# A change to a kernel

A Trainium2 kernel in raw Bass. Each change is traced through the code before it is run; then its result is given, and at the end why.

## The inputs

From the reference program:

~~~python
kernel_name = 'mk_adj_resnorm_d4_adj_r2_c87d3d'
~~~

The reference program's inputs, by name, type and shape:

~~~text
x: float32 [128, 64, 384]
adj: float32 [128, 64, 64]
L0_gnn_Wq: float32 [384, 384]
L0_gnn_Wk: float32 [384, 384]
L0_gnn_Wv: float32 [384, 384]
L0_gnn_bv: float32 [384]
L0_gnn_Wo: float32 [384, 384]
L0_gnn_bo: float32 [384]
L1_gnn_Wq: float32 [384, 384]
L1_gnn_bq: float32 [384]
L1_gnn_Wk: float32 [384, 384]
L1_gnn_bk: float32 [384]
L1_gnn_Wv: float32 [384, 384]
L1_gnn_bv: float32 [384]
L1_gnn_beta: float32 []
L2_gnn_Wl: float32 [2, 384, 384]
L2_gnn_bl: float32 [2, 384]
L2_gnn_Ws: float32 [2, 384, 384]
L2_gnn_bs: float32 [2, 384]
L2_gnn_Wr: float32 [2, 384, 384]
L2_gnn_br: float32 [2, 384]
L2_gnn_ln_w: float32 [2, 384]
L2_gnn_ln_b: float32 [2, 384]
L3_gnn_Wq: float32 [384, 384]
L3_gnn_Wk: float32 [384, 384]
L3_gnn_Wv: float32 [384, 384]
L3_gnn_bv: float32 [384]
L3_gnn_Wo: float32 [384, 384]
L3_gnn_bo: float32 [384]
~~~

## The kernel

This version passes the check below. Parts that the changes do not touch are left out, as marked.

~~~python
from contextlib import ExitStack
import concourse.bass as bass
from concourse import mybir
F32 = mybir.dt.float32
F32R = mybir.dt.float32r
ALU = mybir.AluOpType
ACT = mybir.ActivationFunctionType
AX = mybir.AxisListType
P = 128
NODES = 64
D = 384
KT = D // P
HEADS = 12
PAIRS = HEADS // 2
GPU = P // NODES
UNITS = 4
ROWS = P * UNITS
LN_EPS = 1e-5
LN_EPS_INNER = 1e-12
HEAD_STEP = 84
MASKED = -9000000000000000.0
SPLIT = ((0, 0), (1, 0), (0, 1))
def counted(value):
    return not isinstance(value, int) or value > 0
def inside(index, count):
    return not isinstance(index, int) or 0 <= index < count
def over_groups(eng, groups, group, peeled=1):
    pairs = groups // 2
    for par in range(2):
        group(par, 0, par)
    with eng.Fori(1, pairs - peeled) as pair:
        for par in range(2):
            group(pair * 2 + par, pair, par)
    for pair in range(pairs - peeled, pairs):
        for par in range(2):
            group(pair * 2 + par, pair, par)
def spread(src):
    return src.rearrange("(i k c) (a f) -> i a c k f", k=4 * UNITS, c=32, a=4)
def blocks(raw):
    return raw[:, :, :].rearrange("p t n -> p (t n)").rearrange("p (k f) -> p k f", f=D // 4)
class Shared:
    def __init__(self, nc, ctx, first_mat, first_rows):
        def sb(name, shape, dt=F32):
            return ctx.enter_context(nc.sbuf_tensor(name, shape, dt))
# ... lines 45 to 53 left out
        self.W = [sb(f"w{m}", [P, 2, KT, D], F32R) for m in range(4)]
        self.xa = [sb(f"xa{b}", [P, 4 * UNITS, D // 4]) for b in range(2)]
        self.xF = [sb(f"xF{b}", [P, KT, ROWS]) for b in range(2)]
        self.yo = [sb(f"yo{b}", [P, D]) for b in range(2)]
        self.s_out = [nc.alloc_semaphore(f"s_out{b}") for b in range(2)]
        self.xT = [sb(f"xT{b}", [P, 2, KT, ROWS], F32R) for b in range(2)]
        self.s_xa = [nc.alloc_semaphore(f"s_xa{b}") for b in range(2)]
        self.dve_turn, self.act_x, self.low_x, self.dve_wt, self.act_w, self.dve_w = (
            nc.alloc_semaphore(x) for x in ("dve_turn", "act_x", "low_x", "dve_wt", "act_w", "dve_w"))
        self.s_raw = [nc.alloc_semaphore(f"s_raw{m}") for m in range(4)]
        self.c_v2 = nc.alloc_semaphore("c_v2")
        self.loads = [0] * 4
        c_const = nc.alloc_semaphore("c_const")
        c_heads = nc.alloc_semaphore("c_heads")
        with nc.Block() as block:
            def first(queue, parts):
                for j in parts:
                    queue.dma_start(self.xa[0][32 * j:32 * j + 32, :, :], spread(first_rows)[0, j]).then_inc(self.s_xa[0], 16)
                self.load_matrix(queue, 0, first_mat, True, parts)
            @block.sync
            def _(sp):
                first(sp, (0, 1))
            @block.scalar
            def _(act):
                first(act, (2, 3))
            @block.gpsimd
            def _(pool):
                nc.gpsimd.memset(self.ones[:, :], 1.0).then_inc(c_const, 1)
                nc.gpsimd.memset(self.mhalf[:, :], -0.5).then_inc(c_const, 1)
                nc.gpsimd.memset(self.minus[:, :], -1.0).then_inc(c_const, 1)
                nc.gpsimd.memset(self.epst[:, :], LN_EPS).then_inc(c_const, 1)
                nc.gpsimd.memset(self.epsi[:, :], LN_EPS_INNER).then_inc(c_const, 1)
                pool.wait_ge(c_const, 5)
                nc.gpsimd.affine_select(out=self.ident[:, :], in_=self.ones[:, :], compare_op=ALU.is_equal, fill=0.0,
                                        base=0, pattern=[[-1, P]], channel_multiplier=1).then_inc(c_const, 1)
                nc.gpsimd.memset(self.even_odd[:, :], 0.0).then_inc(c_heads, 1)
                pool.wait_ge(c_heads, 1)
                for head in range(4):
                    nc.gpsimd.memset(self.even_odd[32 * head:32 * head + 32, head % 2:head % 2 + 1], 1.0).then_inc(c_heads, 1)
    def load_matrix(self, queue, m, mat, turned, parts=range(4)):
        if m == 3:
            queue.dma_start(self.raw[m][:, :, :], mat.rearrange("(t p) n -> p t n", p=P)).then_inc(self.s_raw[m], 16)
            self.loads[m] += 16
            return
        for a in parts:
            q = slice(32 * a, 32 * a + 32)
            if turned:
                part = mat.rearrange("(k c) (a f) -> a c k f", c=32, a=4)[a]
                queue.dma_start(blocks(self.raw[m])[q, :, :], part).then_inc(self.s_raw[m], 16)
            else:
                part = mat.rearrange("(a t r) n -> a r t n", a=4, r=32)[a]
                queue.dma_start(self.raw[m][q, :, :], part).then_inc(self.s_raw[m], 16)
            self.loads[m] += 16
    def load(self, sp, mats, turned, free=None):
        for m, mat in enumerate(mats):
            if free:
                free(m)
            self.load_matrix(sp, m, mat, turned)
class Feed:
    def __init__(self, k, src, mats, turned, W, turned_before, tiles_turned, tiles_split):
        self.k, self.src_x, self.mats, self.turned, self.W = k, spread(src), mats, turned, W
        self.rows_base, self.w_base, self.wt_base = KT * 16 * k, 3 * KT * k, 3 * KT * turned_before
        self.tiles_turned, self.tiles_split = tiles_turned, tiles_split
class Pass:
    def __init__(self, nc, ctx, tag):
        self.nc, self.ctx, self.tag, self.sems = nc, ctx, tag, []
    def sb(self, name, shape, dt=F32):
        return self.ctx.enter_context(self.nc.sbuf_tensor(f"{self.tag}_{name}", shape, dt))
    def ps(self, name, shape):
        return self.ctx.enter_context(self.nc.psum_tensor(f"{self.tag}_{name}", shape, F32))
    def sem(self, name):
        self.sems.append(self.nc.alloc_semaphore(f"{self.tag}_{name}"))
        return self.sems[-1]
def attention_pass(nc, tag, src, dst, adj, me, row_bias_cols, scale, wo, bv, bo, beta, edge_factor, groups,
                   shared, nxt):
    units = groups * UNITS
# ... lines 130 to 132 left out
    with ExitStack() as ctx:
        a = Pass(nc, ctx, tag)
        W = me.W
# ... lines 136 to 159 left out
        xr = [a.sb(f"xr{b}", [P, D]) for b in range(2)]
        res = [a.sb(f"res{b}", [P, D]) for b in range(2)]
        ln = [a.sb(f"ln{b}", [P, 12]) for b in range(2)]
        yo, s_out = shared.yo, shared.s_out
        out_base = 16 * (units // 2) * me.k
        ps_s = a.ps("ps_s", [P, 2 * 512])
        logits = ps_s[:, 8:8 + HEADS * HEAD_STEP].rearrange("p (h x) -> p h x", x=HEAD_STEP)
        ps_t = a.ps("ps_t", [P, 2 * 512])
        ps_o = a.ps("ps_o", [P, 512])
        ps_y = a.ps("ps_y", [P, 512])
# ... lines 170 to 172 left out
        pe_wo, act_wo, dve_wo = a.sem("pe_wo"), a.sem("act_wo"), a.sem("dve_wo")
# ... lines 174 to 183 left out
        pool_sub, pool_p, pool_ve, pool_rs, pool_v, pool_xr, pool_res = (
            a.sem(x) for x in ("pool_sub", "pool_p", "pool_ve", "pool_rs", "pool_v", "pool_xr", "pool_res"))
        n_small = 2 + (bo is not None) + (2 if row_bias_cols else 0) + (beta is not None)
        steps = 3 * KT
        AHEAD = (("q", 0), ("q", 1), ("q", 2), ("k", 0), ("k", 1), ("k", 2), ("v", 0), ("v", 1), ("v", 2), ("v", 3))
        BETWEEN = (((), (0,), (1,)), ((), (2,), (3,)), ((4,), (5,), (6,)), ((7,), (8,), (9,)))
        BANKS = (0, 1) * 5 if wo else (0, 1, 2, 0, 1, 2, 0, 1, 2, 1)
        def exists(i):
            return inside(i + 1, groups)
        def bank_of(pos):
            return (*ps_p, ps_y)[BANKS[pos]]
        def user_before(i, pos):
            bank = BANKS[pos]
            while True:
                pos -= 1
                if pos < 0:
                    i, pos = i - 1, pos + len(AHEAD)
                if BANKS[pos] == bank:
                    return i, AHEAD[pos]
        def w_bank(step):
            return (ps_s, ps_t)[step % 2][:, step % 4 // 2 * 512:step % 4 // 2 * 512 + 512]
        def next_bank(step):
            return (*ps_p, ps_y)[step % 3][:, :]
        def has_rows(g):
            return inside(g, groups + (2 if nxt else 0))
        block = ctx.enter_context(nc.Block())
        @block.sync
        def _(sp):
            def rows_in(g, gpar):
                if not has_rows(g):
                    return
                if counted(rb + KT * (g - 1)):
                    sp.wait_ge(dve_turn, rb + KT * (g - 1))
                for j in range(4):
                    part = nxt.src_x[g - groups, j] if isinstance(g, int) and g >= groups else me.src_x[g, j]
                    sp.dma_start(xa[gpar][32 * j:32 * j + 32, :, :], part).then_inc(s_xa[gpar], 16)
            for b in range(2):
                if out_base:
                    sp.wait_ge(s_out[b], out_base)
            if me.k == 0:
                shared.load_matrix(sp, 1, me.mats[1], True)
                rows_in(1, 1)
                shared.load_matrix(sp, 3, me.mats[3], False)
            sp.wait_ge(c_zero, 1)
            for odd in range(2):
                heads = bv.rearrange("(a h o d) -> a h o d", a=1, o=2, d=32)[:, :, odd, :]
                sp.dma_start(bvs[64 * odd:64 * odd + 64, :, 32 * odd:32 * odd + 32],
                             heads.to_broadcast([64, PAIRS, 32])).then_inc(s_small, 16)
# ... lines 232 to 241 left out
            def rows(n, i, s):
                if inside(n, units):
                    if counted(n - 1):
                        sp.wait_ge(dve_res if wo else pool_res, n - 1)
                    sp.dma_start(xr[s % 2][:, :], src_u[i, s]).then_inc(s_xr[s % 2], 16)
            def store(n, i, s):
                if inside(n, units):
                    sp.wait_ge(ready_y, n + 1)
                    sp.dma_start(dst_u[i, s], yo[s % 2][:, :]).then_inc(s_out[s % 2], 16)
            def group(i, pair, par):
                for s in range(UNITS):
                    n = i * UNITS + s
                    if s == 0 and inside(i + 1, groups):
                        if counted((i - 1) * UNITS + UNITS):
                            sp.wait_ge(dve_sc, (i - 1) * UNITS + UNITS)
                        sp.dma_start(edge[1 - par][:, :, :], adj_g[i + 1]).then_inc(s_edge[1 - par], 16)
                    if s == 2:
                        rows_in(i + 4, par)
                    rows(n - 1, *((i, s - 1) if s else (i - 1, UNITS - 1)))
                    store(n - 3, *((i, s - 3) if s == 3 else (i - 1, s + 1)))
            rows_in(2, 0)
            rows_in(3, 1)
            over_groups(sp, groups, group, 2)
            rows(units - 1, groups - 1, 3)
            store(units - 3, groups - 1, 1)
            store(units - 2, groups - 1, 2)
            store(units - 1, groups - 1, 3)
            if nxt is None:
                for b in range(2):
                    sp.wait_ge(s_out[b], out_base + 16 * (units // 2))
        @block.gpsimd
        def _(pool):
            def rstd(n, b):
                if inside(n, units):
                    pool.wait_ge(dve_mv, n + 1)
                    nc.gpsimd.tensor_tensor(ln[b][:, 8:9], ln[b][:, 7:8], epst[:, :], ALU.add).then_inc(pool_ve, 1)
                    pool.wait_ge(pool_ve, n + 1)
                    nc.gpsimd.tensor_tensor(ln[b][:, 9:10], ln[b][:, 8:9], mhalf[:, :], ALU.pow).then_inc(pool_rs, 1)
            def value_bias(n, par, s):
                pool.wait_ge(act_v, n + 1)
                got = v2[par][:, GPU * s:GPU * s + GPU, :, :]
                nc.gpsimd.tensor_tensor(got, got, bvs[:, :, :].unsqueeze(1).to_broadcast([P, GPU, PAIRS, 64]),
                                        ALU.add).then_inc(pool_v, 1)
            def output_bias(n, count, b):
                if not inside(n, units) or bo is None:
                    return
                pool.wait_ge(s_xr[b], 16 * (count + 1))
                nc.gpsimd.tensor_tensor(xr[b][:, :], xr[b][:, :], bos[:, :], ALU.add).then_inc(pool_xr, 1)
            def add_rows(n, count, b):
                if not inside(n, units):
                    return
                pool.wait_ge(s_xr[b], 16 * (count + 1))
                pool.wait_ge(dve_o, n + 1)
                if counted(n - 1):
                    pool.wait_ge(ready_y, n - 1)
                nc.gpsimd.tensor_tensor(res[b][:, :], scaled[b][:, :], xr[b][:, :], ALU.add).then_inc(pool_res, 1)
            def rows_low(g, gpar, t):
                if not has_rows(g) or isinstance(g, int) and KT * g + t < me.tiles_split:
                    return
                pool.wait_ge(act_x, rb + KT * g + t + 1)
                nc.gpsimd.tensor_tensor(xT[gpar][:, 1, t, :], xF[gpar][:, t, :], xT[gpar][:, 0, t, :].bitcast(F32),
                                        ALU.subtract).then_inc(low_x, 1)
# ... lines 304 to 336 left out
                else:
                    add_rows(n, n // 2, n % 2)
                rstd(n - 1, 1 - n % 2)
            rstd(units - 1, 1)
        @block.tensor
        def _(pe):
            def output_weights():
                pe.wait_ge(s_raw[3], loaded[3])
                for t in range(KT):
                    if t == 2:
                        pe.wait_ge(dve_wo, 1)
                    for o in range(KT):
                        last = nc.tensor.transpose((ps_o, ps_y)[t % 2][:, o * P:(o + 1) * P],
                                                   raw[3][:, o, t * P:(t + 1) * P], ident[:, :])
                    last.then_inc(pe_wo, 1)
            def ahead(i, par, pos):
                if not exists(i):
                    return
                bank = bank_of(pos)
                at, (kind, o) = user_before(i, pos)
                if kind == "v":
                    if counted(UNITS * (at + 1) + o + 1):
                        pe.wait_ge(act_v, UNITS * (at + 1) + o + 1)
                else:
                    if counted(6 * (at + 1) + (3 if kind == "k" else 0) + o + 1):
                        pe.wait_ge(act_qk, 6 * (at + 1) + (3 if kind == "k" else 0) + o + 1)
                kind, o = AHEAD[pos]
                pe.wait_ge(act_x, rb + KT * (i + 2))
                pe.wait_ge(low_x, rb + KT * (i + 2))
                rows = xT[1 - par]
                if kind == "v":
                    for c, (l, r) in enumerate(SPLIT):
                        for t in range(KT):
                            last = nc.tensor.matmul(bank[:, :D], rows[:, l, t, o * P:(o + 1) * P], W[2][:, r, t, :],
                                                    start=c + t == 0, stop=c == 2 and t == KT - 1)
                else:
                    m = "qk".index(kind)
                    for c, (l, r) in enumerate(SPLIT):
                        for t in range(KT):
                            last = nc.tensor.matmul(bank[:, :], W[m][:, l, t, o * P:(o + 1) * P], rows[:, r, t, :],
                                                    start=c + t == 0, stop=c == 2 and t == KT - 1)
                last.then_inc(pe_p, 1)
            def scores_may(n, i, s):
                if not inside(n, units):
                    return
                if s == 0:
                    pe.wait_ge(act_qk, 6 * (i + 1))
                if counted(n):
                    pe.wait_ge(dve_sc, n)
            def scores(n, par, s):
                for t in range(KT):
                    for g in range(GPU):
                        for r in range(2):
                            c, q = s * P + g * NODES, slice(64 * r, 64 * r + 64)
                            h = PAIRS * r + 2 * t
                            last = nc.tensor.matmul(logits[g * NODES:(g + 1) * NODES, h:h + 2, :NODES],
                                                    qT[par][q, t, c:c + NODES], k2[par][q, t, :, c:c + NODES],
                                                    start=True, stop=True)
                last.then_inc(pe_s, 1)
            def probs_T(n, b):
                if not inside(n, units):
                    return
                pe.wait_ge(pool_p if wo else act_e, n + 1)
                for h in range(PAIRS):
                    if h in (0, 4):
                        if counted(2 * n - 1 + (h == 4)):
                            pe.wait_ge(act_pT, 2 * n - 1 + (h == 4))
                    last = nc.tensor.transpose(ps_t[:, h * P:(h + 1) * P], pr[b][:, 2 * h:2 * h + 2, :], ident[:, :])
                    if h in (3, 5):
                        last.then_inc(pe_t, 1)
            def values(n, par, s):
                if not inside(n, units):
                    return
                pe.wait_ge(act_pT, 2 * (n + 1))
                pe.wait_ge(pool_v, n + 1)
                if wo:
                    if counted(n):
                        pe.wait_ge(act_o, n)
                    else:
                        pe.wait_ge(dve_wo, KT)
                if counted(n):
                    pe.wait_ge(dve_o, n)
                for t in range(KT):
                    for r in range(2):
                        for g in range(GPU):
# ... lines 422 to 427 left out
                            last = nc.tensor.matmul(ps_o[64 * r:64 * r + 64, t * P + g * NODES:t * P + (g + 1) * NODES],
                                                    v2[par][:, GPU * s + g, 2 * t + r, :],
                                                    pT[s % 2][:, KT * r + t, g * NODES:(g + 1) * NODES],
                                                    start=True, stop=True)
                last.then_inc(pe_o, 1)
            def output(n, b):
                if not inside(n, units) or not wo:
                    return
                pe.wait_ge(act_o, n + 1)
                if counted(n):
                    pe.wait_ge(dve_res, n)
                pe.wait_ge(dve_o, n + 1)
                for c, (l, r) in enumerate(SPLIT):
                    for t in range(KT):
                        last = nc.tensor.matmul(ps_y[:, :D], oT[b][:, l, t, :], W[3][:, r, t, :],
                                                start=c + t == 0, stop=c == 2 and t == KT - 1)
                last.then_inc(pe_y, 1)
# ... lines 445 to 452 left out
            def fill(i, par, s, c):
                for pos in BETWEEN[s][c]:
                    ahead(i, par, pos)
# ... lines 456 to 478 left out
        def _(act):
            def weight_high(feed, step, bank):
                m, t = divmod(step, KT)
                if feed.turned:
                    act.wait_ge(dve_wt, feed.wt_base + step + 1)
                else:
                    act.wait_ge(s_raw[m], (loaded if feed is me else shared.loads)[m])
                got = bank[:, :D] if feed.turned else raw[m][:, t, :]
                nc.scalar.activation(feed.W[m][:, 0, t, :], got, ACT.Copy).then_inc(act_w, 1)
            def output_weight_high(t):
                act.wait_ge(pe_wo, t + 1)
                nc.scalar.activation(W[3][:, 0, t, :], (ps_o, ps_y)[t % 2][:, :D], ACT.Copy).then_inc(act_wo, 1)
            def rows_high(g, gpar, t):
                if not has_rows(g) or isinstance(g, int) and KT * g + t < me.tiles_split:
                    return
                act.wait_ge(dve_turn, rb + KT * g + t + 1)
                if counted(g - 1):
                    act.wait_ge(pe_p, 10 * (g - 1))
                nc.scalar.activation(xT[gpar][:, 0, t, :], xF[gpar][:, t, :], ACT.Copy).then_inc(act_x, 1)
            def taken(g, gpar, idx, bank):
                act.wait_ge(pe_p, 10 * g + idx + 1)
# ... lines 500 to 528 left out
            def ahead(i, par, pos):
                if exists(i):
                    kind, o = AHEAD[pos]
                    taken(i + 1, 1 - par, {"q": 0, "k": 3, "v": 6}[kind] + o, bank_of(pos))
            def fill(i, par, s, c):
                for pos in BETWEEN[s][c]:
                    ahead(i, par, pos)
# ... lines 536 to 554 left out
            def probs_T(n, b):
                if not inside(n, units):
                    return
                for half, (lo, hi) in enumerate(((0, 4), (4, 6))):
                    act.wait_ge(pe_t, 2 * n + half + 1)
                    if counted(n - 1):
                        act.wait_ge(pe_o, n - 1)
                    nc.scalar.activation(pT[b][:, lo:hi, :], ps_t[:, lo * P:hi * P].rearrange("p (h q) -> p h q", q=P),
                                         ACT.Copy).then_inc(act_pT, 1)
            def exp(n, b):
                act.wait_ge(pool_sub, n + 1)
                nc.scalar.activation(pr[b][:, :, :], pr[b][:, :, :], ACT.Exp).then_inc(act_e, 1)
            def values(n, b):
                if not inside(n, units) or not wo:
                    return
                act.wait_ge(pe_o, n + 1)
                if counted(n - 1):
                    act.wait_ge(pe_y, n - 1)
                if counted(n - 1):
                    act.wait_ge(dve_o, n - 1)
                nc.scalar.activation(oT[b][:, 0, :, :], ps_o[:, :D].rearrange("p (t q) -> p t q", q=P),
                                     ACT.Copy).then_inc(act_o, 1)
            def normed(n, count, b):
                if not inside(n, units) or not wo:
                    return
                act.wait_ge(dve_mv, n + 1)
                nc.scalar.activation(ln[b][:, 10:11], ln[b][:, 6:7], ACT.Copy, scale=-1.0).then_inc(act_nm, 1)
                act.wait_ge(pool_rs, n + 1)
                act.wait_ge(act_nm, 2 * n + 1)
                nc.scalar.activation(ln[b][:, 11:12], ln[b][:, 10:11], ACT.Copy, scale=ln[b][:, 9:10]).then_inc(act_nm, 1)
                act.wait_ge(act_nm, 2 * n + 2)
                if counted(out_base + 16 * count):
                    act.wait_ge(s_out[b], out_base + 16 * count)
                nc.scalar.activation(yo[b][:, :], res[b][:, :], ACT.Identity, bias=ln[b][:, 11:12],
                                     scale=ln[b][:, 9:10]).then_inc(ready_y, 1)
# ... lines 590 to 617 left out
        def _(dve):
            nc.vector.memset(bvs[:, :, :], 0.0).then_inc(c_zero, 1)
            def weight_turned(feed, step, bank, banks):
                m, t = divmod(step, KT)
                if not feed.turned:
                    return
                dve.wait_ge(s_raw[m], (loaded if feed is me else shared.loads)[m])
                if step >= banks:
                    dve.wait_ge(dve_w, feed.w_base + step - banks + 1)
                nc.vector.transpose(bank[:, :D], blocks(raw[m])[:, :, 32 * t:32 * t + 32]).then_inc(dve_wt, 1)
            def weight_low(feed, step, bank):
                m, t = divmod(step, KT)
                dve.wait_ge(act_w, feed.w_base + step + 1)
                got = bank[:, :D] if feed.turned else raw[m][:, t, :]
                nc.vector.tensor_tensor(feed.W[m][:, 1, t, :], got, feed.W[m][:, 0, t, :].bitcast(F32),
                                        ALU.subtract).then_inc(dve_w, 1)
            def output_weight_low(t):
                dve.wait_ge(act_wo, t + 1)
                nc.vector.tensor_tensor(W[3][:, 1, t, :], (ps_o, ps_y)[t % 2][:, :D], W[3][:, 0, t, :].bitcast(F32),
                                        ALU.subtract).then_inc(dve_wo, 1)
            def rows_turned(g, gpar, t):
                if not has_rows(g) or isinstance(g, int) and KT * g + t < me.tiles_turned:
                    return
                dve.wait_ge(s_xa[gpar], 64 * (8 * me.k + gpair(g, gpar) + 1))
                if counted(rb + KT * (g - 2) + t + 1):
                    dve.wait_ge(act_x, rb + KT * (g - 2) + t + 1)
                    dve.wait_ge(low_x, rb + KT * (g - 2) + t + 1)
                nc.vector.transpose(xF[gpar][:, t, :], xa[gpar][:, :, 32 * t:32 * t + 32]).then_inc(dve_turn, 1)
            def gpair(g, gpar):
                return g // 2 if isinstance(g, int) else pi[0] + 1
            pi = [0]
            def edges(g, pair, gpar):
                if not inside(g, groups):
                    return
                dve.wait_ge(s_edge[gpar], 16 * (pair + 1))
                if beta is not None:
                    dve.wait_ge(dve_bias, g)
                    nc.vector.tensor_scalar(off[:, :, :], edge[gpar][:, :, :], 0.0, MASKED, ALU.is_le, ALU.mult).then_inc(dve_off, 1)
                    dve.wait_ge(dve_off, g + 1)
                    nc.vector.scalar_tensor_tensor(out=sbias[gpar][:, :, :], in0=edge[gpar][:, :, :], scalar=betas[:, 0:1],
                                                   in1=off[:, :, :], op0=ALU.mult, op1=ALU.add).then_inc(dve_bias, 1)
                else:
                    nc.vector.tensor_scalar(sbias[gpar][:, :, :], edge[gpar][:, :, :], edge_factor, 0.0, ALU.mult, ALU.add).then_inc(dve_bias, 1)
            def softmax_max(n, par, s):
                b = s % 2
# ... lines 663 to 674 left out
            def softmax_min(n, s):
                b = s % 2
                if wo:
                    nc.vector.tensor_reduce(st[b][:, 1, :], sc[b][:, :, :], AX.X, ALU.min).then_inc(dve_mn, 1)
# ... lines 679 to 729 left out
            def normed(n, count, b):
                if not inside(n, units) or wo:
                    return
                dve.wait_ge(pool_rs, n + 1)
                dve.wait_ge(dve_mv, n + 1)
                if counted(out_base + 16 * count):
                    dve.wait_ge(s_out[b], out_base + 16 * count)
                nc.vector.tensor_scalar(yo[b][:, :], res[b][:, :], ln[b][:, 6:7], ln[b][:, 9:10], ALU.subtract,
                                        ALU.mult).then_inc(ready_y, 1)
# ... lines 739 to 791 left out
def digcn_pass(nc, tag, dst, adj, me, row_biases, ln_scale, ln_shift, residual_src, groups, shared, nxt):
    units = groups * UNITS
    LEFT, RIGHT, SELF = range(3)
    adj_g = adj.rearrange("(i u p) k -> i p u k", u=UNITS, p=P)
    dst_n = dst.rearrange("(n p) d -> n p d", p=P)
    ends = residual_src is not None
    if ends:
        res_u = residual_src.rearrange("(i u p) d -> i u p d", u=UNITS, p=P)
    with ExitStack() as ctx:
        a = Pass(nc, ctx, tag)
        W = me.W
# ... lines 803 to 809 left out
        after = a.sb("after", [P, P])
        before = a.sb("before", [P, P])
# ... lines 812 to 824 left out
        aT = [a.sb(f"aT{b}", [P, UNITS, P]) for b in range(2)]
        hlr = [a.sb(f"hlr{b}", [P, GPU, D]) for b in range(2)]
        hs = [a.sb(f"hs{b}", [P, D]) for b in range(2)]
        c0 = [a.sb(f"c0{b}", [P, D]) for b in range(2)]
        c1 = [a.sb(f"c1{b}", [P, D]) for b in range(2)]
        c2 = [a.sb(f"c2{b}", [P, D]) for b in range(2)]
        ln = [a.sb(f"ln{b}", [P, 22]) for b in range(2)]
        xr = [a.sb(f"xr{b}", [P, D]) for b in range(2)]
        c3 = [a.sb(f"c3{b}", [P, D]) for b in range(2)]
        yo, s_out = shared.yo, shared.s_out
        out_base = 16 * (units // 2) * me.k
        ps_h = [a.ps(f"ps_h{m}", [P, 512]) for m in range(3)]
        ps_c = a.ps("ps_c", [P, 512])
        ps_u = a.ps("ps_u", [P, 512])
        ps_a = a.ps("ps_a", [P, 512])
        products_all = ps_u[:, :UNITS * NODES].rearrange("p (u c) -> p u c", u=UNITS)
        ps_gain = a.ps("ps_gain", [P, 512])
        ps_shift = a.ps("ps_shift", [P, 512])
        held = ps_gain[:, D:].rearrange("p (j c) -> p j c", j=2)
# ... lines 844 to 847 left out
        act_h, act_e, act_a, act_z, act_y = (
            a.sem(x) for x in ("act_h", "act_e", "act_a", "act_z", "act_y"))
# ... lines 850 to 852 left out
        dve_c, dve_bn, dve_mv, dve_g, dve_o, dve_bn2, dve_mv2 = (
            a.sem(x) for x in ("dve_c", "dve_bn", "dve_mv", "dve_g", "dve_o", "dve_bn2", "dve_mv2"))
        pool_h, pool_d, pool_pick, pool_ve, pool_rs, pool_res, pool_ve2, pool_rs2, pool_nb2 = (
            a.sem(x) for x in ("pool_h", "pool_d", "pool_pick", "pool_ve", "pool_rs", "pool_res", "pool_ve2", "pool_rs2",
                               "pool_nb2"))
# ... lines 858 to 862 left out
        def has_rows(g):
            return inside(g, groups + 2)
        UNIT_OF_STEP = (3, 4, 5, *range(units - 8, units - 2))
        def steps_at(i, s, later):
            if not isinstance(i, int):
                return ()
            return tuple(j for j, n in enumerate(UNIT_OF_STEP) if n + later == i * UNITS + s)
        block = ctx.enter_context(nc.Block())
        @block.sync
        def _(sp):
            def rows_in(g, gpar):
                if not has_rows(g):
                    return
                sp.wait_ge(dve_turn, rb + KT * (g - 1))
                for j in range(4):
                    part = nxt.src_x[g - groups, j] if isinstance(g, int) and g >= groups else me.src_x[g, j]
                    sp.dma_start(xa[gpar][32 * j:32 * j + 32, :, :], part).then_inc(s_xa[gpar], 16)
            sp.dma_start(edge[0][:, :, :], adj_g[0]).then_inc(s_edge[0], 16)
            for b in range(2):
                sp.wait_ge(s_out[b], out_base)
            sp.dma_start(own[:, :], row_biases[SELF].to_broadcast([P, D])).then_inc(s_small, 16)
            for g in range(GPU):
                for m in (LEFT, RIGHT):
                    half = (g + m) % 2
                    sp.dma_start(sides[half * NODES:(half + 1) * NODES, g, :],
                                 row_biases[m].to_broadcast([NODES, D])).then_inc(s_small, 16)
            sp.dma_start(wt[0][:, :], ln_scale.to_broadcast([P, D])).then_inc(s_small, 16)
            sp.dma_start(wt[1][:, :], ln_shift.to_broadcast([P, D])).then_inc(s_small, 16)
            rows_in(2, 0)
            shared.load(sp, nxt.mats, nxt.turned)
            def rows(n, i, s):
                if inside(n, units):
                    if counted(n - 1):
                        sp.wait_ge(pool_res, n - 1)
                    sp.dma_start(xr[s % 2][:, :], res_u[i, s]).then_inc(s_xr[s % 2], 16)
            def store(n, s):
                if inside(n, units):
                    sp.wait_ge(act_y, n + 1)
                    sp.dma_start(dst_n[n], yo[s % 2][:, :]).then_inc(s_out[s % 2], 16)
            def group(i, pair, par):
                for s in range(UNITS):
                    n = i * UNITS + s
                    if s == 1 and inside(i + 1, groups):
                        if counted(i):
                            sp.wait_ge(pool_d, i)
                        sp.dma_start(edge[1 - par][:, :, :], adj_g[i + 1]).then_inc(s_edge[1 - par], 16)
                    if s == 1:
                        rows_in(i + 3, 1 - par)
                    if ends:
                        rows(n - 1, *((i, s - 1) if s else (i - 1, UNITS - 1)))
                    store(n - 4, s)
            over_groups(sp, groups, group, 2)
            if ends:
                rows(units - 1, groups - 1, 3)
            store(units - 4, 0)
            store(units - 3, 1)
            store(units - 2, 2)
            store(units - 1, 3)
        @block.gpsimd
        def _(pool):
# ... lines 923 to 949 left out
            def gpair(g, gpar):
                return g // 2 if isinstance(g, int) else pi[0] + (1 if gpar == 0 else 0)
            pi = [0]
            def rstd(n, b, eps, at, ready, ve, rs):
                if inside(n, units):
                    pool.wait_ge(ready, n + 1)
                    nc.gpsimd.tensor_tensor(ln[b][:, at + 2:at + 3], ln[b][:, at + 1:at + 2], eps[:, :], ALU.add).then_inc(ve, 1)
                    pool.wait_ge(ve, n + 1)
                    nc.gpsimd.tensor_tensor(ln[b][:, at + 3:at + 4], ln[b][:, at + 2:at + 3], mhalf[:, :], ALU.pow).then_inc(rs, 1)
            def outer_norm(n, b):
                if inside(n, units) and ends:
                    rstd(n, b, epst, 17, dve_mv2, pool_ve2, pool_rs2)
                    nc.gpsimd.tensor_tensor(ln[b][:, 21:22], ln[b][:, 17:18], minus[:, :], ALU.mult).then_inc(pool_nb2, 1)
                    pool.wait_ge(pool_rs2, n + 1)
                    pool.wait_ge(pool_nb2, 2 * n + 1)
                    nc.gpsimd.tensor_tensor(ln[b][:, 21:22], ln[b][:, 21:22], ln[b][:, 20:21], ALU.mult).then_inc(pool_nb2, 1)
            def inner_norm(n, b):
                rstd(n, b, epsi, 6, dve_mv, pool_ve, pool_rs)
            def add_rows(n, count, b):
                if inside(n, units) and ends:
                    pool.wait_ge(s_xr[b], 16 * (count + 1))
                    pool.wait_ge(act_z, n + 1)
                    nc.gpsimd.tensor_tensor(c3[b][:, :], c3[b][:, :], xr[b][:, :], ALU.add).then_inc(pool_res, 1)
            def rows_low(g, gpar, tiles=range(KT)):
                if not has_rows(g):
                    return
                for t in tiles:
                    if isinstance(g, int) and KT * g + t < me.tiles_split:
                        continue
                    pool.wait_ge(act_x, rb + KT * g + t + 1)
                    nc.gpsimd.tensor_tensor(hT[gpar][:, 1, t, :], hF[gpar][:, t, :], hT[gpar][:, 0, t, :].bitcast(F32),
                                            ALU.subtract).then_inc(pool_x, 1)
            def side_biases(n, b):
                pool.wait_ge(act_h, taken * n + 2)
                pool.wait_ge(s_small, 16 * n_small)
                nc.gpsimd.tensor_tensor(hlr[b][:, :, :], hlr[b][:, :, :], sides[:, :, :], ALU.add).then_inc(pool_h, 1)
            rows_low(0, 0)
            for step in range(1, 3):
# ... lines 988 to 1005 left out
                        attention(i + 1, 1 - par, 2)
            over_groups(pool, groups, group)
            outer_norm(units - 4, 0)
            add_rows(units - 3, units // 2 - 2, 1)
            inner_norm(units - 1, 1)
            add_rows(units - 2, units // 2 - 1, 0)
            outer_norm(units - 3, 1)
            add_rows(units - 1, units // 2 - 1, 1)
            outer_norm(units - 2, 0)
            outer_norm(units - 1, 1)
        @block.tensor
        def _(pe):
            def products(g, gpar):
                if not inside(g, groups):
                    return
                pe.wait_ge(dve_turn, rb + KT * (g + 1))
                if counted(g):
                    pe.wait_ge(dve_u, g)
                for u in range(UNITS):
                    for t in range(KT):
                        for b in range(GPU):
                            q = slice(u * P + b * NODES, u * P + (b + 1) * NODES)
                            last = nc.tensor.matmul(ps_u[b * NODES:(b + 1) * NODES, u * NODES:(u + 1) * NODES],
                                                    hF[gpar][:, t, q], hF[gpar][:, t, q], start=t == 0, stop=t == KT - 1)
                last.then_inc(pe_u, 1)
            def attention_T(g):
                if not inside(g, groups):
                    return
                pe.wait_ge(dve_wide, g + 1)
                if counted(g):
                    pe.wait_ge(act_a, g)
                for u in range(UNITS):
                    last = nc.tensor.transpose(ps_a[:, u * P:(u + 1) * P], wide[:, u, :, :], ident[:, :])
                last.then_inc(pe_a, 1)
            def project(n, i, gpar, s, m):
                if s == 0 and m == LEFT:
# ... lines 1042 to 1055 left out
            def context(n, gpar, s):
                if not inside(n, units):
                    return
                pe.wait_ge(pool_h, n + 1)
                if counted(ga[0]):
                    pe.wait_ge(act_a, ga[0])
                if counted(n):
                    pe.wait_ge(dve_c, n)
                for g in range(GPU):
                    q = slice(g * NODES, (g + 1) * NODES)
                    last = nc.tensor.matmul(ps_c[q, :D], aT[gpar][:, s, q], hlr[s % 2][:, g, :], start=True, stop=True)
                last.then_inc(pe_c, 1)
# ... lines 1068 to 1088 left out
        def _(act):
            def weight_high(step):
                m, t = divmod(step, KT)
                act.wait_ge(dve_wt, nxt.wt_base + step + 1)
                nc.scalar.activation(nxt.W[m][:, 0, t, :], wt[step % 3][:, :], ACT.Copy).then_inc(act_w, 1)
            def rows_high(g, gpar, t):
                if not has_rows(g) or isinstance(g, int) and KT * g + t < me.tiles_split:
                    return
                act.wait_ge(dve_turn, rb + KT * g + t + 1)
                if counted(g - 1):
                    act.wait_ge(pe_h, 3 * UNITS * (g - 1))
                nc.scalar.activation(hT[gpar][:, 0, t, :], hF[gpar][:, t, :], ACT.Copy).then_inc(act_x, 1)
            def attention(g, gpar, step):
                if not inside(g, groups):
                    return
                if step == 1:
                    act.wait_ge(dve_u, g + 1)
                    if counted(g):
                        act.wait_ge(pool_d, g)
                    nc.scalar.activation(u2[:, :, :], u1[:, :, :], ACT.Exp, scale=float(D) ** -0.5).then_inc(act_e, 1)
                else:
                    act.wait_ge(pe_a, g + 1)
                    nc.scalar.activation(aT[gpar][:, :, :], ps_a[:, :].rearrange("p (u q) -> p u q", u=UNITS),
                                         ACT.Copy).then_inc(act_a, 1)
            def left_right(n, b, m):
                act.wait_ge(pe_h, 3 * n + m + 1)
                if counted(n - 1):
                    act.wait_ge(pe_c, n - 1)
                for g in range(GPU):
                    half = (g + m) % 2
                    i = nc.scalar.activation(hlr[b][half * NODES:(half + 1) * NODES, g, :],
                                             ps_h[m][g * NODES:(g + 1) * NODES, :D], ACT.Copy)
                i.then_inc(act_h, 1)
            def relu(n, count, b):
                if not inside(n, units):
                    return
                act.wait_ge(dve_o, n + 1)
                if ends:
                    if counted(n - 1):
                        act.wait_ge(act_y, n - 1)
                    nc.scalar.activation(c3[b][:, :], c2[b][:, :], ACT.Relu).then_inc(act_z, 1)
                else:
                    if counted(out_base + 16 * count):
                        act.wait_ge(s_out[b], out_base + 16 * count)
                    nc.scalar.activation(yo[b][:, :], c2[b][:, :], ACT.Relu).then_inc(act_y, 1)
            def normed(n, count, b):
                if inside(n, units) and ends:
                    act.wait_ge(pool_nb2, 2 * (n + 1))
                    if counted(out_base + 16 * count):
                        act.wait_ge(s_out[b], out_base + 16 * count)
                    nc.scalar.activation(yo[b][:, :], c3[b][:, :], ACT.Identity, bias=ln[b][:, 21:22],
                                         scale=ln[b][:, 20:21]).then_inc(act_y, 1)
            for t in range(KT):
                rows_high(0, 0, t)
            attention(0, 0, 1)
            def group(i, pair, par):
                for s in range(UNITS):
                    n, b = i * UNITS + s, s % 2
                    left_right(n, b, LEFT)
                    if s == 0:
# ... lines 1149 to 1155 left out
                    for step in steps_at(i, s, 1):
                        weight_high(step)
                    normed(n - 4, pair * 4 + 2 * par + s // 2 - 2, b)
                    relu(n - 2, pair * 4 + 2 * par + s // 2 - 1, b)
                    if s == 0:
                        attention(i, par, 2)
            over_groups(act, groups, group)
            normed(units - 4, units // 2 - 2, 0)
            relu(units - 2, units // 2 - 1, 0)
            normed(units - 3, units // 2 - 2, 1)
            relu(units - 1, units // 2 - 1, 1)
            for n in (units - 2, units - 1):
                normed(n, units // 2 - 1, n % 2)
        @block.vector
        def _(dve):
            def weight_turned(step):
                m, t = divmod(step, KT)
                dve.wait_ge(s_raw[m], shared.loads[m])
                if step >= 3:
                    dve.wait_ge(dve_w, nxt.w_base + step - 2)
                nc.vector.transpose(wt[step % 3][:, :], blocks(raw[m])[:, :, 32 * t:32 * t + 32]).then_inc(dve_wt, 1)
            def weight_low(step):
                m, t = divmod(step, KT)
                dve.wait_ge(act_w, nxt.w_base + step + 1)
                nc.vector.tensor_tensor(nxt.W[m][:, 1, t, :], wt[step % 3][:, :], nxt.W[m][:, 0, t, :].bitcast(F32),
                                        ALU.subtract).then_inc(dve_w, 1)
            def rows_turned(g, gpar, t):
                if not has_rows(g) or isinstance(g, int) and KT * g + t < me.tiles_turned:
                    return
                dve.wait_ge(s_xa[gpar], 64 * (8 * me.k + gpair(g, gpar) + 1))
                if counted(g - 1):
                    dve.wait_ge(pe_u, g - 1)
                dve.wait_ge(act_x, rb + KT * (g - 2) + t + 1)
                dve.wait_ge(pool_x, rb + KT * (g - 2) + t + 1)
                nc.vector.transpose(hF[gpar][:, t, :], xa[gpar][:, :, 32 * t:32 * t + 32]).then_inc(dve_turn, 1)
            def gpair(g, gpar):
                return g // 2 if isinstance(g, int) else pi[0] + 1
# ... lines 1193 to 1230 left out
            def itself(n, b):
                if not inside(n, units):
                    return
                dve.wait_ge(pe_h, 3 * n + 3)
                nc.vector.tensor_tensor(hs[b][:, :], ps_h[SELF][:, :D], own[:, :], ALU.add).then_inc(dve_s, 1)
            def context(n, g, gpar, s):
                if not inside(n, units):
# ... lines 1238 to 1242 left out
                nc.vector.scalar_tensor_tensor(out=c0[b][:, :], in0=hs[b][:, :], scalar=diag[gpar][:, s:s + 1],
                                               in1=ps_c[:, :D], op0=ALU.mult, op1=ALU.add).then_inc(dve_c, 1)
                dve.wait_ge(dve_c, n + 1)
                nc.vector.bn_stats(ln[b][:, 0:6], c0[b][:, :]).then_inc(dve_bn, 1)
                dve.wait_ge(s_small, 16)
                dve.wait_ge(dve_bn, n + 1)
                nc.vector.bn_aggr(ln[b][:, 6:8], ln[b][:, 0:6]).then_inc(dve_mv, 1)
            def inner_norm(n, b):
                if not inside(n, units):
                    return
                dve.wait_ge(dve_mv, n + 1)
                nc.vector.scalar_tensor_tensor(out=c1[b][:, :], in0=c0[b][:, :], scalar=ln[b][:, 6:7], in1=ps_gain[:, :D],
                                               op0=ALU.subtract, op1=ALU.mult).then_inc(dve_g, 1)
                dve.wait_ge(dve_g, n + 1)
                dve.wait_ge(pool_rs, n + 1)
                if counted(n - 1):
                    dve.wait_ge(act_z if ends else act_y, n - 1)
                nc.vector.scalar_tensor_tensor(out=c2[b][:, :], in0=c1[b][:, :], scalar=ln[b][:, 9:10], in1=ps_shift[:, :D],
                                               op0=ALU.mult, op1=ALU.add).then_inc(dve_o, 1)
            def outer_stats(n, b):
                if not inside(n, units) or not ends:
                    return
                dve.wait_ge(pool_res, n + 1)
                nc.vector.bn_stats(ln[b][:, 11:17], c3[b][:, :]).then_inc(dve_bn2, 1)
                dve.wait_ge(s_small, 16)
                dve.wait_ge(dve_bn2, n + 1)
                nc.vector.bn_aggr(ln[b][:, 17:19], ln[b][:, 11:17]).then_inc(dve_mv2, 1)
            dve.wait_ge(c_mask, masks)
            nc.vector.tensor_copy(held, halves[:, :, :]).then_inc(c_held, 1)
            dve.wait_ge(c_held, 1)
            for step in range(5):
                attention(0, 0, step)
            dve.wait_ge(s_small, 16 * n_small)
# ... lines 1276 to 1311 left out
def graph_layers(nc, ins, out):
    def flat(name):
        return ins[name].rearrange("b n d -> (b n) d")
    x, adj = flat("x"), flat("adj")
    groups = x.shape[0] // ROWS
    kept = [nc.dram_tensor(f"rows{k}", (x.shape[0], D), F32, kind="Internal").ap() for k in range(4)]
# ... lines 1318 to 1334 left out
    feeds[3].W = [between.enter_context(nc.sbuf_tensor(f"second{m}", [P, 2, KT, D], F32R)) for m in range(3)]
# ... lines 1336 to 1343 left out
_INS = (["x", "adj"] + [f"L0_gnn_{k}" for k in ("Wq", "Wk", "Wv", "bv", "Wo", "bo")]
# ... lines 1345 to 1347 left out
def kernel(**inputs):
# ... lines 1349 to 1353 left out
    for name in _INS:
# ... lines 1355 to 1358 left out
        ins[name] = nc.dram_tensor(f"in_{name}", a.shape, mybir.dt.from_np(a.dtype), kind="ExternalInput").ap()
    out = nc.dram_tensor("out", tuple(inputs["x"].shape), F32, kind="ExternalOutput").ap()
# ... lines 1361 to 1363 left out
~~~

## The check

Each version is built for the chip and then run in the instruction-level simulator with its race detector on. The run must end, and the outputs must be finite and agree with the reference within bounds. A version can fail by a data race, a semaphore race, a deadlock, NaN or inf, wrong values, a read of memory that it has not written, or a refusal by the build. The simulator fills memory that was never written with NaN and refuses most reads of bytes that still belong to an earlier tile.

## Change 1, to the kernel above

~~~diff
--- before.py
+++ after.py
@@ -217,9 +217,6 @@
                 for j in range(4):
                     part = nxt.src_x[g - groups, j] if isinstance(g, int) and g >= groups else me.src_x[g, j]
                     sp.dma_start(xa[gpar][32 * j:32 * j + 32, :, :], part).then_inc(s_xa[gpar], 16)
-            for b in range(2):
-                if out_base:
-                    sp.wait_ge(s_out[b], out_base)
             if me.k == 0:
                 shared.load_matrix(sp, 1, me.mats[1], True)
                 rows_in(1, 1)
@@ -259,6 +256,9 @@
                         rows_in(i + 4, par)
                     rows(n - 1, *((i, s - 1) if s else (i - 1, UNITS - 1)))
                     store(n - 3, *((i, s - 3) if s == 3 else (i - 1, s + 1)))
+            for b in range(2):
+                if out_base:
+                    sp.wait_ge(s_out[b], out_base)
             rows_in(2, 0)
             rows_in(3, 1)
             over_groups(sp, groups, group, 2)
@@ -343,10 +343,8 @@
             def output_weights():
                 pe.wait_ge(s_raw[3], loaded[3])
                 for t in range(KT):
-                    if t == 2:
-                        pe.wait_ge(dve_wo, 1)
                     for o in range(KT):
-                        last = nc.tensor.transpose((ps_o, ps_y)[t % 2][:, o * P:(o + 1) * P],
+                        last = nc.tensor.transpose((ps_o, ps_y, ps_t)[t][:, o * P:(o + 1) * P],
                                                    raw[3][:, o, t * P:(t + 1) * P], ident[:, :])
                     last.then_inc(pe_wo, 1)
             def ahead(i, par, pos):
@@ -397,6 +395,8 @@
                 if not inside(n, units):
                     return
                 pe.wait_ge(pool_p if wo else act_e, n + 1)
+                if wo and isinstance(n, int) and n == 0:
+                    pe.wait_ge(dve_wo, KT)
                 for h in range(PAIRS):
                     if h in (0, 4):
                         if counted(2 * n - 1 + (h == 4)):
@@ -487,7 +487,7 @@
                 nc.scalar.activation(feed.W[m][:, 0, t, :], got, ACT.Copy).then_inc(act_w, 1)
             def output_weight_high(t):
                 act.wait_ge(pe_wo, t + 1)
-                nc.scalar.activation(W[3][:, 0, t, :], (ps_o, ps_y)[t % 2][:, :D], ACT.Copy).then_inc(act_wo, 1)
+                nc.scalar.activation(W[3][:, 0, t, :], (ps_o, ps_y, ps_t)[t][:, :D], ACT.Copy).then_inc(act_wo, 1)
             def rows_high(g, gpar, t):
                 if not has_rows(g) or isinstance(g, int) and KT * g + t < me.tiles_split:
                     return
@@ -633,7 +633,7 @@
                                         ALU.subtract).then_inc(dve_w, 1)
             def output_weight_low(t):
                 dve.wait_ge(act_wo, t + 1)
-                nc.vector.tensor_tensor(W[3][:, 1, t, :], (ps_o, ps_y)[t % 2][:, :D], W[3][:, 0, t, :].bitcast(F32),
+                nc.vector.tensor_tensor(W[3][:, 1, t, :], (ps_o, ps_y, ps_t)[t][:, :D], W[3][:, 0, t, :].bitcast(F32),
                                         ALU.subtract).then_inc(dve_wo, 1)
             def rows_turned(g, gpar, t):
                 if not has_rows(g) or isinstance(g, int) and KT * g + t < me.tiles_turned:
@@ -831,6 +831,8 @@
         ln = [a.sb(f"ln{b}", [P, 22]) for b in range(2)]
         xr = [a.sb(f"xr{b}", [P, D]) for b in range(2)]
         c3 = [a.sb(f"c3{b}", [P, D]) for b in range(2)]
+        def outer(n, b):
+            return c1[b] if isinstance(n, int) and n == units - 1 else c3[b]
         yo, s_out = shared.yo, shared.s_out
         out_base = 16 * (units // 2) * me.k
         ps_h = [a.ps(f"ps_h{m}", [P, 512]) for m in range(3)]
@@ -878,8 +880,6 @@
                     part = nxt.src_x[g - groups, j] if isinstance(g, int) and g >= groups else me.src_x[g, j]
                     sp.dma_start(xa[gpar][32 * j:32 * j + 32, :, :], part).then_inc(s_xa[gpar], 16)
             sp.dma_start(edge[0][:, :, :], adj_g[0]).then_inc(s_edge[0], 16)
-            for b in range(2):
-                sp.wait_ge(s_out[b], out_base)
             sp.dma_start(own[:, :], row_biases[SELF].to_broadcast([P, D])).then_inc(s_small, 16)
             for g in range(GPU):
                 for m in (LEFT, RIGHT):
@@ -888,6 +888,8 @@
                                  row_biases[m].to_broadcast([NODES, D])).then_inc(s_small, 16)
             sp.dma_start(wt[0][:, :], ln_scale.to_broadcast([P, D])).then_inc(s_small, 16)
             sp.dma_start(wt[1][:, :], ln_shift.to_broadcast([P, D])).then_inc(s_small, 16)
+            for b in range(2):
+                sp.wait_ge(s_out[b], out_base)
             rows_in(2, 0)
             shared.load(sp, nxt.mats, nxt.turned)
             def rows(n, i, s):
@@ -969,7 +971,7 @@
                 if inside(n, units) and ends:
                     pool.wait_ge(s_xr[b], 16 * (count + 1))
                     pool.wait_ge(act_z, n + 1)
-                    nc.gpsimd.tensor_tensor(c3[b][:, :], c3[b][:, :], xr[b][:, :], ALU.add).then_inc(pool_res, 1)
+                    nc.gpsimd.tensor_tensor(outer(n, b)[:, :], outer(n, b)[:, :], xr[b][:, :], ALU.add).then_inc(pool_res, 1)
             def rows_low(g, gpar, tiles=range(KT)):
                 if not has_rows(g):
                     return
@@ -1124,9 +1126,9 @@
                     return
                 act.wait_ge(dve_o, n + 1)
                 if ends:
-                    if counted(n - 1):
+                    if counted(n - 1) and outer(n, b) is c3[b]:
                         act.wait_ge(act_y, n - 1)
-                    nc.scalar.activation(c3[b][:, :], c2[b][:, :], ACT.Relu).then_inc(act_z, 1)
+                    nc.scalar.activation(outer(n, b)[:, :], c2[b][:, :], ACT.Relu).then_inc(act_z, 1)
                 else:
                     if counted(out_base + 16 * count):
                         act.wait_ge(s_out[b], out_base + 16 * count)
@@ -1136,7 +1138,7 @@
                     act.wait_ge(pool_nb2, 2 * (n + 1))
                     if counted(out_base + 16 * count):
                         act.wait_ge(s_out[b], out_base + 16 * count)
-                    nc.scalar.activation(yo[b][:, :], c3[b][:, :], ACT.Identity, bias=ln[b][:, 21:22],
+                    nc.scalar.activation(yo[b][:, :], outer(n, b)[:, :], ACT.Identity, bias=ln[b][:, 21:22],
                                          scale=ln[b][:, 20:21]).then_inc(act_y, 1)
             for t in range(KT):
                 rows_high(0, 0, t)
@@ -1162,8 +1164,8 @@
             over_groups(act, groups, group)
             normed(units - 4, units // 2 - 2, 0)
             relu(units - 2, units // 2 - 1, 0)
+            relu(units - 1, units // 2 - 1, 1)
             normed(units - 3, units // 2 - 2, 1)
-            relu(units - 1, units // 2 - 1, 1)
             for n in (units - 2, units - 1):
                 normed(n, units // 2 - 1, n % 2)
         @block.vector
@@ -1263,7 +1265,7 @@
                 if not inside(n, units) or not ends:
                     return
                 dve.wait_ge(pool_res, n + 1)
-                nc.vector.bn_stats(ln[b][:, 11:17], c3[b][:, :]).then_inc(dve_bn2, 1)
+                nc.vector.bn_stats(ln[b][:, 11:17], outer(n, b)[:, :]).then_inc(dve_bn2, 1)
                 dve.wait_ge(s_small, 16)
                 dve.wait_ge(dve_bn2, n + 1)
                 nc.vector.bn_aggr(ln[b][:, 17:19], ln[b][:, 11:17]).then_inc(dve_mv2, 1)
~~~

### Trace

1. The hunks in order.
 - (a) `attention_pass` sync queue: the waits on `s_out[b]` for `out_base` move from before the small loads to just before `rows_in(2, 0)`.
 - (b) `output_weights`: turn t=2 goes to `ps_t` instead of `ps_o`, and `pe.wait_ge(dve_wo, 1)` is dropped.
 - (c) `probs_T` on the tensor queue: new wait on `dve_wo` for KT at n == 0.
 - (d), (e) The ACT and DVE readers of the turned Wo use the same third bank.
 - (f) `digcn_pass`: `outer(n, b)` gives `c1[b]` for unit units-1, else `c3[b]`.
 - (g) digcn sync queue: the `s_out` waits move after the bias and scale loads.
 - (h) `add_rows`, `relu`, `normed` and `outer_stats` use `outer`; `relu` drops its `act_y` wait for the last unit.
 - (i) ACT tail: `relu(units - 1, ...)` moves before `normed(units - 3, ...)`.

2. Hunk (a). Do DMAs that now run earlier need the previous pass's stores? For k=0 `out_base` is 0, so nothing changes there. For k>0 the printed load is `bvs`, an input read, guarded by `c_zero`. Stores read `yo`, which belongs to `Shared`, so these loads overwrite no bytes a store still reads. DRAM rows are read by `rows_in(2, 0)` and by `rows(0, ...)` inside the first group; both follow the moved waits. Lines 232 to 241 are left out. The printed part closes.

3. Hunk (g). `edge[0]` was already loaded ahead of the waits. `own`, `sides` and `wt` take inputs, and the first DRAM row read, `rows_in(2, 0)`, still follows the waits. No cycle arises, because `s_out` is raised by stores already issued.

4. Hunks (b), (d), (e). With KT=3, t picks `ps_o`, `ps_y`, `ps_t`, columns 0 to 383: one bank of 512 fp32 each. Writer and readers agree: PE raises `pe_wo`, ACT waits `t + 1` and raises `act_wo`, DVE waits that and raises `dve_wo`. With three distinct banks the dropped wait for reuse of `ps_o` is not needed for that reuse.
 `ps_t` has another user: `w_bank(step)` returns its first bank at step % 4 == 1, so steps 1 and 5 of 9. Does PE reach t=2 after those are consumed? The call site of `output_weights` and the tensor prologue lie in left-out lines, so this stays open and is not counted.

5. Hunk (c). `probs_T(0)` is the first attention write of `ps_t`, and `dve_wo >= 3` covers the DVE read of t=2, which itself follows the ACT read. Group 0 is peeled, so n is a Python int and the wait is emitted. `values(0)` already waited for `dve_wo` KT, so the wait only moves earlier. A cycle would need ACT or DVE to handle Wo after its share of unit 0's transposed probabilities; those call positions are left out.

6. Hunks (f) and (h), the buffer `c1[1]` at units-1 (odd, so b=1). `relu(units-1)` writes it after `act.wait_ge(dve_o, n + 1)`, that is `dve_o >= units`. The DVE instruction raising that value is the last reader of `c1[1]`. No later unit writes it. `add_rows` waits `act_z >= units`, `outer_stats` waits `pool_res >= units`, and `normed` waits `pool_nb2`. The data buffer is ordered, and dropping the `act_y` wait is sound for it, since `c3[1]` stays with units-3.

7. Hunk (i), progress. The new ACT tail is normed(U-4), relu(U-2), relu(U-1), normed(U-3), normed(U-2), normed(U-1). relu(U-2) waits `act_y >= U-3`, met by normed(U-4). relu(U-1) needs `dve_o` U, so `inner_norm(U-1)`, which needs `pool_rs` U and `act_z >= U-2`; the latter is relu(U-3) in the last group. Pool's `inner_norm(units - 1, 1)` is preceded by `outer_norm(U-4)` and `add_rows(U-3)`, neither needing normed(U-3). No printed line closes a cycle.

8. Hunk (i), other bytes. What did the old order protect besides `c3[1]`? normed(U-3) reads `bias=ln[b][:, 21:22], scale=ln[b][:, 20:21]` with b=1. Pool's `outer_norm(units - 1, 1)` writes `ln[1]` columns 19 and 20 through `rstd` with at=17, and column 21 through the two multiplies. So Pool overwrites the scale and bias that normed(U-3) reads.

9. Which wait holds Pool back? `outer_norm` has no wait on `act_y`. Its waits are `dve_mv2 >= U`, `pool_ve2`, `pool_rs2` and `pool_nb2`. Following `dve_mv2` U back: `outer_stats(U-1)` waits `pool_res >= U`; `add_rows(U-1)` waits `act_z >= U`, raised by relu(U-1).
 Before the change relu(U-1) came after normed(U-3) and waited `act_y >= n - 1 = U-2`, which is exactly normed(U-3) complete. The chain act_y → act_z → pool_res → dve_mv2 therefore protected `ln[1]` too. After the change relu(U-1) is ahead of normed(U-3) and carries no such wait, so `act_z` U says nothing about it.

10. Other routes from normed(U-3) to Pool. `s_xr` for unit U-1: `rows(units - 1, ...)` waits `pool_res >= U-2` and precedes the four tail stores; the last store in the loop is unit U-5, needing only `act_y >= U-4`. `outer_norm(U-3)` runs before normed(U-3) and cannot follow it. `outer_norm(U-2)` follows `dve_mv2` U-1, which rests on `act_z` U-1, also before normed(U-3). The printed DVE `inner_norm` waits `act_z` when `ends`, not `act_y`. The DVE tail is left out; the printed helpers carry no `act_y` wait for an `ends` pass. The Trainium skill's overview page states that engines run in parallel and are ordered only through semaphores, so the ACT read and the Pool writes of `ln[1][:, 20:22]` are unordered.

11. Weighing. The open `ps_t` and placement questions rest on unseen lines. The certain fault is the missing order between normed(U-3) reading `ln[1]` columns 20 and 21 and `outer_norm(U-1)` rewriting them, in the pass with `ends`. Pool's long dependency chain may leave the values right in time, but nothing orders the accesses. The forecast is a data race reported on `ln1` in the last units of the digcn pass.

Verdict before the run: it fails with a data race (chance of passing: 8 in 100).

### Result

The version failed with a data race.

~~~text
RaceCondition: Single-core race (core 0)
WRITE(l21_ln1) without proper synchronization with prior op READ(l21_ln1) which is Activation instruction #2457, but this WRITE is only synchronized with Activation instructions through #2456.
Prior Instruction I-14778 : ACT Activation wait:S[s_out1]>=2016 out=[dt.float32@yo1_set:[[384, 128], [1, 384]]] in=[dt.float32@l21_c31_set:[[384, 128], [1, 384]], dt.float32@l21_ln1_set+21:[[22, 128], [1, 1]], dt.float32@l21_ln1_set+20:[[22, 128], [1, 1]], 0] func=ActivationFunctionType.Identity  update:S[l21_act_y]++1
Current Instruction I-13062 :  PL TensorTensor wait:S[l21_pool_ve2]>=64 out=[dt.float32@l21_ln1_set+20:[[22, 128], [1, 1]]] in=[dt.float32@l21_ln1_set+19:[[22, 128], [1, 1]], dt.float32@mhalf_set:[[1, 128], [1, 1]]] op=AluOpType.pow  update:S[l21_pool_rs2]++1
~~~

## Trying a fix

Steps 8 and 9 found this fault. READ #2457 is `normed(units - 3, ...)` with `s_out1` at 2016; #2456 is the moved `relu(units - 1, ...)`. The WRITE of `ln1` column 20, after `pool_ve2` 64, is `outer_norm(units - 1, 1)`. Pool needs `act_y` at 62.

~~~diff
--- before.py
+++ after.py
@@ -1015,4 +1015,6 @@
             add_rows(units - 1, units // 2 - 1, 1)
             outer_norm(units - 2, 0)
+            if ends:
+                pool.wait_ge(act_y, units - 2)
             outer_norm(units - 1, 1)
         @block.tensor
~~~

The count `units - 2` is reached when `normed(units - 3, ...)` completes, so both columns 20 and 21 are read before Pool rewrites them. That read needs only `outer_norm(units - 3, 1)` and earlier stores, all ahead of the new wait, so no cycle arises. The moved `relu` stays early. The remaining risk is in left-out lines, chiefly `ps_t` in the first pass, which this run apparently got through. A pass is likely. Chance of passing: 91 in 100.

The patched version passed the check.

The run confirms that the `act_y` wait orders the pair in the simulator; the patched version was not run on a chip. It cures the fault and keeps the relu early. Pool's add into column 19 now waits too; a wait just before the `pow` would spare it. The forecast's "needs only" is false: `relu(units - 1, ...)` now precedes the read and needs `inner_norm(units - 1, 1)`, also ahead of Pool's new wait. No hunk was tested alone.

## Why change 1 failed

A read on one engine and a later write on another need a semaphore chain from the read's completion to the write. Before the change, `act.wait_ge(act_y, n - 1)` in `relu` supplied it. The change drops that wait for the last unit and moves its relu ahead of the read, so `act_z` at 64 no longer shows that `normed(units - 3, ...)` has read. `outer` gives that relu `c1[1]`, which frees `c3[1]` but not `ln[1]`.

The overview page of the Trainium skill has engines synchronize only through semaphores, so a chip could normalize unit 61 with unit 63's scale or bias (not run).

The trace in hindsight. The trace's forecast was right. Steps 8 and 9 decided it: the first found Pool rewriting columns of `ln[1]` that are still to be read, the second what had carried the order. Both hold, and so does step 10, which ruled out the other printed routes.

Steps 2, 4 and 5 met left-out lines, and step 10 the unseen DVE tail; the message confirms that nothing there ordered the pair. The patched version keeps the `ps_t` turn, the moved `s_out` waits and the new `dve_wo` wait, so those doubts are settled for the simulator.

To carry over. When a buffer is swapped so that a wait can be dropped and an instruction moved earlier, list every other buffer whose reuse hung on that wait or on the old position, such as the small statistics tile here, and find for each what still orders its reuse.
